# A change to a kernel

A Trainium2 kernel in raw Bass. Each change is traced through the code before it is run; then its result is given, and at the end why.

## The inputs

From the reference program:

~~~python
kernel_name = 'mk_adj_preln_d2_adj_256_c91f43'
~~~

The reference program's inputs, by name, type and shape:

~~~text
x: float32 [16, 1024, 256]
adj: int32 [16, 1024, 1024]
L0_gnn_a_0: float32 [256, 1]
L0_gnn_a_1: float32 [256, 1]
L0_gnn_a_2: float32 [256, 1]
L0_gnn_a_3: float32 [256, 1]
L1_gnn_W: float32 [4, 256, 64]
L1_gnn_a_src: float32 [4, 5, 64]
L1_gnn_a_dst: float32 [4, 5, 64]
L1_gnn_bias: float32 [4, 64]
L1_gnn_ln_gamma: float32 [4, 64]
L1_gnn_ln_beta: float32 [4, 64]
~~~

## The kernel

This version passes the check below. Parts that the changes do not touch are left out, as marked.

~~~python
from contextlib import ExitStack
import concourse.bass as bass
from concourse import mybir
ALU = mybir.AluOpType
ACT = mybir.ActivationFunctionType
F32 = mybir.dt.float32
# ... lines 7 to 12 stand in the diff
R = N // P
C = D // P
K0 = 4
# ... lines 16 to 25 stand in the diff
    def did(self, ins):
        ins.then_inc(self.sem, 1)
        self.n += 1
    def settle(self):
        self.eng.wait_ge(self.sem, self.start + self.n)
def constants(nc, ctx, ins):
    sb = lambda name, shape, dt: ctx.enter_context(nc.sbuf_tensor(name, shape, dt))
    sem = lambda name: ctx.enter_context(nc.semaphore(name))
    k = {
# ... lines 35 to 45 stand in the diff
        sm = lambda name: own.enter_context(nc.semaphore(name))
        attn_rows = tb("attn_rows", [2 * HT, E], F32)
        attn_cols = tb("attn_cols", [E, 2 * HT], F32)
        wT = tb("wT", [E, H, D], F32)
        rows = tb("rows", [1, 3, D], F32)
        ones = tb("ones", [1, P], F32)
        ps_wT = pb("ps_wT", [P, 2, 512])
        ps_wa = pb("ps_wa", [P, C, 2 * HT])
# ... lines 54 to 56 left out
        filled, ident_ready, turned, turned_out, folded, spread = (
            sm(n) for n in ("filled", "ident_ready", "turned", "turned_out", "folded", "spread"))
        block = own.enter_context(nc.Block())
        @block.sync
        def _(sp):
            for h in range(H):
                sp.dma_start(wa[:, :, h * E:(h + 1) * E],
                             ins["L1_gnn_W"][h].rearrange("(c p) e -> p c e", p=P)).then_inc(w_in, 16)
            for k_, name in enumerate(["L0_gnn_a_0", "L0_gnn_a_1", "L0_gnn_a_2", "L0_gnn_a_3"]):
                sp.dma_start(aT[:, :, k_:k_ + 1],
                             ins[name].rearrange("(c p) o -> p c o", p=P),
                             allow_slow_non_contiguous=True).then_inc(w_in, 16)
            sp.wait_ge(w_in, 16 * (H + K0))
        @block.scalar
        def _(act):
            for i, name in enumerate(["L1_gnn_a_src", "L1_gnn_a_dst"]):
                act.dma_start(attn_rows[i * HT:(i + 1) * HT, :],
                              ins[name].rearrange("h t e -> (h t) e")).then_inc(attn_in, 16)
            for i, name in enumerate(["L1_gnn_bias", "L1_gnn_ln_gamma", "L1_gnn_ln_beta"]):
                act.dma_start(rows[:, i, :], ins[name].rearrange("(o h) e -> o (h e)", o=1)).then_inc(rows_in, 16)
            act.wait_ge(rows_in, 48)
# ... lines 78 to 96 stand in the diff
                for c in range(C):
                    last = pe.transpose(ps_wT[0:E, h // 2, (h % 2) * D + c * P:(h % 2) * D + (c + 1) * P],
                                        wa[:, c, h * E:(h + 1) * E], ident[:])
# ... lines 100 to 106 stand in the diff
            pe.wait_ge(turned_out, 2)
            for c in range(C):
                for h in range(H):
                    for s in range(2):
                        col = s * HT + h * T1
                        last = pe.matmul(ps_wa[:, c, col:col + T1], wT[:, h, c * P:(c + 1) * P],
                                         attn_cols[:, col:col + T1], start=True, stop=True)
            last.then_inc(folded, 1)
        @block.vector
        def _(dve):
            dve.wait_ge(turned, 1)
            dve.tensor_copy(wT[:].rearrange("p (a b) d -> p a (b d)", a=2), ps_wT[0:E, :, :]).then_inc(turned_out, 1)
            dve.tensor_copy(attn_cols[:], ps_at[0:E, 0:2 * HT]).then_inc(turned_out, 1)
            dve.wait_ge(spread, 1)
            flat = bgb[:].rearrange("p a d -> p (a d)")
# ... lines 122 to 132 stand in the diff
        sem = lambda name: ctx.enter_context(nc.semaphore("g_" + name))
        xs = sb("xs", [P, R, D], F32)
        hs = sb("hs", [P, R, D], F32)
        hT = sb("hT", [P, C, N], F32)
        stats = sb("stats", [P, R, 6], F32)
        mv = sb("mv", [P, R, 2], F32)
        sd = sb("sd", [P, R], F32)
        rstd = sb("rstd", [P, R], F32)
        shift = sb("shift", [P, R], F32)
        adj_t = sb("adj_t", [P, N], I32)
        masks = sb("masks", [P, T1 + 1, N], U8)
        lhs = sb("lhs", [P, K0, C, P], F32)
        S = sb("S", [P, N], F32)
        tmp = sb("tmp", [P, N], F32)
        probs = sb("probs", [P, N], F32)
        pT = sb("pT", [P, R, P], F32)
        neg = sb("neg", [P, N], F32)
        nm = sb("nm", [P, 1], F32)
        rs = sb("rs", [P, 1], F32)
        rinv = sb("rinv", [P, 1], F32)
        hw = sb("hw", [P, R, WN], F32)
# ... lines 154 to 157 left out
        hst = sb("hst", [P, H, 6], F32)
# ... lines 159 to 164 left out
        x_in, adj_in, masked = sem("x_in"), sem("adj_in"), sem("masked")
        stats_ready, sd_ready, norm_ready, h_ready = sem("stats_ready"), sem("sd_ready"), sem("norm_ready"), sem("h_ready")
        hT_psum, hT_ready = sem("hT_psum"), sem("hT_ready")
        ln_step, t0_step, t1_step = sem("ln_step"), sem("t0_step"), sem("t1_step")
        lhs_ready, e_ready, e_copied, e_used = sem("lhs_ready"), sem("e_ready"), sem("e_copied"), sem("e_used")
        m_ready, p_ready, pt_psum, pt_ready = sem("m_ready"), sem("p_ready"), sem("pt_psum"), sem("pt_ready")
        o_ready, o_used = sem("o_ready"), sem("o_used")
        proj_ready, proj_used, row_ready, row_used = sem("proj_ready"), sem("proj_used"), sem("row_ready"), sem("row_used")
        src_ready, z_ready, z_used = sem("src_ready"), sem("z_ready"), sem("z_used")
# ... lines 174 to 180 stand in the diff
            nc.vector.wait_ge(signal, value)
            nc.vector.memset(idle[:], 0.0)
        def guarded(eng, body):
            if flag is None:
                body()
            else:
                need = eng.value_load(flag, min_val=0, max_val=1)
                with eng.If(need > 0):
                    body()
        @block.sync
        def _(sp):
            def body():
                with sp.Fori(0, B) as b:
                    sp.wait_ge(out_stored, b * (16 * R) + 1)
                    sp.dma_start(xs[:], x[b, :, :].rearrange("(r p) d -> p r d", p=P)).then_inc(x_in, 16)
                    for layer in range(2):
                        with sp.Fori(0, R) as t:
                            sp.wait_ge(masked, b * (2 * R) + layer * R + t + 1)
                            sp.dma_start(adj_t[:], adj[b, bass.ts(t, P), :]).then_inc(adj_in, 16)
                            if layer:
                                sp.wait_ge(out_ready, b * R + t + 1)
# ... lines 202 to 207 stand in the diff
                pe.wait_ge(h_ready, n)
                for r in range(R):
                    for c in range(C):
                        last = pe.transpose(ps_e[:, 2 * c + r // 4, (r % 4) * P:(r % 4 + 1) * P],
                                            hs[:, r, c * P:(c + 1) * P], ident[:])
                last.then_inc(hT_psum, 1)
            def transpose_p():
                for j in range(R):
                    last = pe.transpose(ps_t[:, j // 4, (j % 4) * P:(j % 4 + 1) * P],
# ... lines 217 to 222 stand in the diff
                        n = b * R + t
                        pe.wait_ge(hT_ready, b * 2 + 1)
                        pe.wait_ge(lhs_ready, n + 1)
                        for q in range(K0):
                            pe.wait_ge(e_used, n * K0 + max(q - 1, 0) + 1)
                            for half in range(2):
# ... lines 229 to 232 left out
                            last.then_inc(e_ready, 1)
                        pe.wait_ge(p_ready, n + 1)
                        transpose_p().then_inc(pt_psum, 1)
                        pe.wait_ge(pt_ready, n + 1)
# ... lines 237 to 239 left out
                        last.then_inc(o_ready, 1)
# ... lines 241 to 277 left out
        def _(act):
            def norm(n):
                act.wait_ge(stats_ready, n)
                act.activation(sd[:], mv[:, :, 1], ACT.Sqrt, bias=eps[:, 0:1]).then_inc(sd_ready, 1)
                act.wait_ge(norm_ready, n)
                for r in range(R):
                    last = act.activation(hs[:, r, :], xs[:, r, :], ACT.Relu,
                                          bias=shift[:, r:r + 1], scale=rstd[:, r:r + 1])
                last.then_inc(h_ready, 1)
            def body():
                with act.Fori(0, B) as b:
# ... lines 289 to 309 left out
                    with act.Fori(0, R) as t:
                        act.wait_ge(src_ready, b * R + t + 1)
                        for h in range(H):
                            n = b * (R * H) + t * H + h
                            for q in range(T1):
                                act.wait_ge(z_used, n * T1 + q + 1)
                                col = D + h * T1 + q
                                act.activation(tmp[:], dst[:, h * T1 + q, :], ACT.Identity,
                                               bias=hwt[:, col:col + 1]).then_inc(z_ready, 1)
# ... lines 319 to 328 left out
        def _(dve):
            def norm(n, first):
                s = Steps(dve, ln_step, first)
                for r in range(R):
                    last = dve.bn_stats(stats[:, r, :], xs[:, r, :])
                s.did(last)
                stand(s.sem, s.start + s.n)
                for r in range(R):
                    last = dve.bn_aggr(mv[:, r, :], stats[:, r, :])
                last.then_inc(stats_ready, 1)
                dve.wait_ge(sd_ready, n)
                s.did(dve.reciprocal(rstd[:], sd[:]))
                s.settle()
                dve.scalar_tensor_tensor(shift[:], mv[:, :, 0], -1.0, rstd[:], ALU.mult, ALU.mult).then_inc(norm_ready, 1)
                dve.wait_ge(hT_psum, n)
                for c in range(C):
                    last = dve.tensor_copy(hT[:, c, :], ps_e[:, 2 * c:2 * c + 2, :].rearrange("p a n -> p (a n)"))
                last.then_inc(hT_ready, 1)
                stand(hT_ready, n)
                assert s.n == LN_STEPS
            def body():
# ... lines 350 to 353 left out
                with dve.Fori(0, B) as b:
# ... lines 355 to 392 left out
                    with dve.Fori(0, R) as t:
# ... lines 394 to 429 left out
                        stand(s.sem, s.start + s.n)
# ... lines 431 to 439 left out
                        s.did(last)
                        s.settle()
                        s.did(dve.tensor_tensor(ot[:], ot[:], bgb[:, 1, :], ALU.mult))
                        s.settle()
                        s.did(dve.tensor_tensor(ot[:], ot[:], bgb[:, 2, :], ALU.add))
                        s.settle()
# ... lines 446 to 455 stand in the diff
    import numpy as _np
    import concourse.bacc as _bacc
    from concourse import mybir as _mybir
    from concourse.bass_utils import run_bass_kernel_spmd as _run
    nc = _bacc.Bacc("TRN2", target_bir_lowering=False, num_devices=1)
    arrays, aps = {}, {}
# ... lines 462 to 469 left out
~~~

## The check

Each version is built for the chip and then run in the instruction-level simulator with its race detector on. The run must end, and the outputs must be finite and agree with the reference within bounds. A version can fail by a data race, a semaphore race, a deadlock, NaN or inf, wrong values, a read of memory that it has not written, or a refusal by the build. The simulator fills memory that was never written with NaN and refuses most reads of bytes that still belong to an earlier tile. The race detector takes semaphore waits and drains, with what follows from them, as order. Queue order serves between TensorE's matmuls and transposes, except in the row-tile case below; on another engine it does not order a compute instruction's write after an earlier compute instruction's read, whatever the distance. It also counts as data races, when nothing orders them, two engines on one PSUM bank and 32-partition quadrant, reads included; two matmuls from different row tiles of one tiling mode into one bank and quadrant; and two Pool instructions in which different Q7 cores both read or both write the same 16 partitions, the cores being counted from each operand's start partition. A wait on an engine's compute instruction covers its earlier compute instructions. Most reads of SBUF or PSUM bytes last written under another tensor's name are refused, padding included.

## Change 1, to the kernel above

~~~diff
--- before.py
+++ after.py
@@ -7,6 +7,7 @@
 BF16 = mybir.dt.bfloat16
 I32 = mybir.dt.int32
 U8 = mybir.dt.uint8
+U32 = mybir.dt.uint32
 AX_X = mybir.AxisListType.X
 P = 128
 B, N, D = 16, 1024, 256
@@ -16,10 +17,19 @@
 H, E, T1 = 4, 64, 5
 HT = H * T1
 WN = D + 2 * HT
+WF = D + 2 * H
 LN_EPS = 1e-5
 HEAD_EPS = 1e-6
 SLOPE0, SLOPE1 = 0.2, 0.01
 NEG0, NEG1 = -9000000000000000.0, -1000000000.0
+BIG = 2.0 ** 90
+SPREAD = 60.0
+CAP = 64.0
+UNITS = R * H
+Q_RING = 4
+ADJ_RING = 2
+LIMIT = 2.0 ** 80
+UNIT_PLAN = [(0, 0, 0)] * 3 + [(0, 0, 4)] + [(3, 4, 0)] * 3 + [(3, 2, 2)]
 class Steps:
     def __init__(self, eng, sem, start=0):
         self.eng, self.sem, self.start, self.n = eng, sem, start, 0
@@ -35,11 +45,16 @@
         "ident": sb("ident", [P, P], F32),
         "aT": sb("aT", [P, C, K0], F32),
         "wa": sb("wa", [P, C, WN], F32),
-        "sel": sb("sel", [2 * HT, HT, P], F32),
         "bgb": sb("bgb", [P, 3, D], F32),
         "eps": sb("eps", [P, 2], F32),
+        "identb": sb("identb", [P, P], BF16),
+        "one": sb("one", [P, 1], F32),
+        "half": sb("half", [P, R * H], F32),
+        "pick": sb("pick", [3 * H, H, P], BF16),
+        "wf": sb("wf", [P, C, WF], F32),
     }
-    ident, aT, wa, sel, bgb, eps = (k[n] for n in ("ident", "aT", "wa", "sel", "bgb", "eps"))
+    identb, one, half, pick, wf = (k[n] for n in ("identb", "one", "half", "pick", "wf"))
+    ident, aT, wa, bgb, eps = (k[n] for n in ("ident", "aT", "wa", "bgb", "eps"))
     with ExitStack() as own:
         tb = lambda name, shape, dt: own.enter_context(nc.sbuf_tensor(name, shape, dt))
         pb = lambda name, shape: own.enter_context(nc.psum_tensor(name, shape, F32))
@@ -78,19 +93,24 @@
         @block.gpsimd
         def _(pool):
             pool.memset(ident[:], 0.0).then_inc(filled, 1)
-            pool.memset(sel[:], 0.0).then_inc(filled, 1)
             pool.memset(ones[:], 1.0).then_inc(filled, 1)
             pool.memset(eps[:, 0:1], LN_EPS).then_inc(filled, 1)
             pool.memset(eps[:, 1:2], HEAD_EPS).then_inc(filled, 1)
-            pool.wait_ge(filled, 5)
+            pool.memset(one[:], 1.0).then_inc(filled, 1)
+            pool.memset(half[:], -0.5).then_inc(filled, 1)
+            pool.memset(pick[:], 0.0).then_inc(filled, 1)
+            pool.wait_ge(filled, 7)
             pool.affine_select(out=ident[:], in_=ident[:], compare_op=ALU.not_equal, fill=1.0, base=0,
                                pattern=[[-1, P]], channel_multiplier=1).then_inc(ident_ready, 1)
-            pool.affine_select(out=sel[:], in_=sel[:], compare_op=ALU.not_equal, fill=1.0, base=-HT,
-                               pattern=[[-1, HT], [0, P]], channel_multiplier=1).then_inc(ident_ready, 1)
-            pool.wait_ge(ident_ready, 2)
+            pool.wait_ge(ident_ready, 1)
+            pool.tensor_copy(identb[:], ident[:]).then_inc(ident_ready, 1)
+            for part in range(3):
+                pool.affine_select(out=pick[:], in_=pick[:], compare_op=ALU.not_equal, fill=1.0, base=-part * H,
+                                   pattern=[[-1, H], [0, P]], channel_multiplier=1).then_inc(ident_ready, 1)
+                pool.wait_ge(ident_ready, 3 + part)
         @block.tensor
         def _(pe):
-            pe.wait_ge(ident_ready, 2)
+            pe.wait_ge(ident_ready, 1)
             pe.wait_ge(w_in, 16 * (H + K0))
             pe.wait_ge(attn_in, 32)
             for h in range(H):
@@ -100,7 +120,7 @@
             last = pe.transpose(ps_at[0:E, 0:2 * HT], attn_rows[:], ident[0:2 * HT, 0:2 * HT])
             last.then_inc(turned, 1)
             pe.wait_ge(rows_in, 48)
-            pe.wait_ge(filled, 5)
+            pe.wait_ge(filled, 7)
             flat = rows[:, :, :].rearrange("p a d -> p (a d)")
             pe.matmul(ps_rows[:, 0, :], ones[:], flat[:, 0:512], start=True, stop=True)
             pe.matmul(ps_rows[:, 1, 0:D], ones[:], flat[:, 512:768], start=True, stop=True).then_inc(spread, 1)
@@ -122,11 +142,16 @@
             dve.tensor_copy(flat[:, 0:512], ps_rows[:, 0, :])
             dve.tensor_copy(flat[:, 512:768], ps_rows[:, 1, 0:D])
             dve.wait_ge(folded, 1)
-            dve.tensor_copy(wa[:, :, D:WN], ps_wa[:])
+            dve.tensor_copy(wa[:, :, D:WN], ps_wa[:]).then_inc(folded, 1)
+            dve.wait_ge(folded, 2)
+            dve.tensor_copy(wf[:, :, 0:D], wa[:, :, 0:D])
+            for s in range(2):
+                dve.tensor_copy(wf[:, :, D + s * H:D + (s + 1) * H],
+                                wa[:, :, D + s * HT:D + (s + 1) * HT].rearrange("p c (h t) -> p c h t", h=H)[:, :, :, 0])
     return k
 def general_path(nc, k, ins, out, flag):
     x, adj = ins["x"], ins["adj"]
-    ident, aT, wa, sel, bgb, eps = (k[n] for n in ("ident", "aT", "wa", "sel", "bgb", "eps"))
+    ident, aT, wa, bgb, eps = (k[n] for n in ("ident", "aT", "wa", "bgb", "eps"))
     with ExitStack() as ctx:
         sb = lambda name, shape, dt: ctx.enter_context(nc.sbuf_tensor("g_" + name, shape, dt))
         pb = lambda name, shape: ctx.enter_context(nc.psum_tensor("g_" + name, shape, F32))
@@ -174,7 +199,9 @@
         m1_ready, p1_ready, pt1_psum, pt1_ready, o1_ready, o1_used = (
             sem(n) for n in ("m1_ready", "p1_ready", "pt1_psum", "pt1_ready", "o1_ready", "o1_used"))
         hst_ready, hsd_ready, out_ready, out_stored = sem("hst_ready"), sem("hsd_ready"), sem("out_ready"), sem("out_stored")
+        sel = sb("sel", [2 * HT, HT, P], F32)
         idle = sb("idle", [P, 1], F32)
+        sel_zero, sel_ready = sem("sel_zero"), sem("sel_ready")
         neg_ready = sem("neg_ready")
         block = ctx.enter_context(nc.Block())
         def stand(signal, value):
@@ -202,6 +229,14 @@
                                 sp.dma_start(out[b, bass.ts(t, P), :], ot[:]).then_inc(out_stored, 16)
                 sp.wait_ge(out_stored, 16 * R * B + 1)
             guarded(sp, body)
+        @block.gpsimd
+        def _(pool):
+            def body():
+                pool.memset(sel[:], 0.0).then_inc(sel_zero, 1)
+                pool.wait_ge(sel_zero, 1)
+                pool.affine_select(out=sel[:], in_=sel[:], compare_op=ALU.not_equal, fill=1.0, base=-HT,
+                                   pattern=[[-1, HT], [0, P]], channel_multiplier=1).then_inc(sel_ready, 1)
+            guarded(pool, body)
         @block.tensor
         def _(pe):
             def transpose_h(n):
@@ -217,6 +252,7 @@
                                         probs[:, j * P:(j + 1) * P], ident[:])
                 return last
             def body():
+                pe.wait_ge(sel_ready, 1)
                 with pe.Fori(0, B) as b:
                     transpose_h(b * 2 + 1)
                     with pe.Fori(0, R) as t:
@@ -446,10 +482,541 @@
                         dve.tensor_tensor(ot[:], ot[:], xs[:, bass.ts(t, 1), :].rearrange("p a d -> p (a d)"), ALU.add).then_inc(out_ready, 1)
                         assert s.n == T1_STEPS
             guarded(dve, body)
+def need(eng, signal, value):
+    if not isinstance(value, int) or value > 0:
+        eng.wait_ge(signal, value)
+def plain_path(nc, k, ins, out, flag):
+    x, adj = ins["x"], ins["adj"]
+    ident, identb, aT, wf, bgb, eps, one, half, pick = (
+        k[n] for n in ("ident", "identb", "aT", "wf", "bgb", "eps", "one", "half", "pick"))
+    with ExitStack() as ctx:
+        sb = lambda name, shape, dt=F32: ctx.enter_context(nc.sbuf_tensor("f_" + name, shape, dt))
+        pb = lambda name, shape, dt=F32: ctx.enter_context(nc.psum_tensor("f_" + name, shape, dt))
+        xs = [sb(f"xs{i}", [P, R, D]) for i in range(2)]
+        hs = [sb(f"hs{i}", [P, R, D]) for i in range(2)]
+        hT = sb("hT", [P, C, N])
+        ahT = sb("ahT", [P, C, N])
+        adj_t = [sb(f"adj{i}", [P, N], I32) for i in range(ADJ_RING)]
+        off = [sb(f"off{i}", [P, N], BF16) for i in range(ADJ_RING)]
+        mT = [sb(f"mT{i}", [P, R, N], BF16) for i in range(2)]
+        pos = sb("pos", [P, N])
+        ps = [sb(f"ps{i}", [P, N]) for i in range(2)]
+        rs = [sb(f"rs{i}", [P, 1]) for i in range(2)]
+        rinv = sb("rinv", [P, 1])
+        nm = sb("nm", [P, R])
+        pT = sb("pT", [P, R, P])
+        stats0, mv0, var0, rstd0, shift0 = sb("stats0", [P, R, 6]), sb("mv0", [P, R, 2]), sb("var0", [P, R]), sb("rstd0", [P, R]), sb("shift0", [P, R])
+        stats1, mv1, var1, rstd1, shift1 = sb("stats1", [P, R, 6]), sb("mv1", [P, R, 2]), sb("var1", [P, R]), sb("rstd1", [P, R]), sb("shift1", [P, R])
+        h1 = sb("h1", [P, R, D])
+        h1T = sb("h1T", [P, C, N])
+        hw = sb("hw", [P, R, WF])
+        hb = sb("hb", [P, R, H, E + 1])
+        ends = sb("ends", [P, 2 * H])
+        all_ends = sb("all_ends", [P, 2 * H])
+        argb, argu, argc = sb("argb", [P, R, H]), sb("argu", [P, R, H]), sb("argc", [P, R, H])
+        V, U, rest = sb("V", [P, R, H]), sb("U", [P, R, H]), sb("rest", [P, 2, R, H])
+        parts = sb("parts", [P, R, 3, H], BF16)
+        uT = sb("uT", [3 * H, N], BF16)
+        ub = [sb(f"ub{h}", [P, N]) for h in range(H)]
+        qs = [sb(f"qs{i}", [P, N]) for i in range(Q_RING)]
+        ninv = sb("ninv", [P, R])
+        y = sb("y", [P, R, D])
+        hst = sb("hst", [P, R * H, 6])
+        hsum, hdif, hm2, hsq, hvar, hve, hrstd = (sb(n, [P, R * H]) for n in ("hsum", "hdif", "hm2", "hsq", "hvar", "hve", "hrstd"))
+        xb = sb("xb", [P, R, D])
+        idle = sb("idle", [P, 1])
+        idle_p = sb("idle_p", [P, 1])
+        worst = sb("worst", [P, B])
+        spread = sb("spread", [P, B, H])
+        good = sb("good", [P, B * (H + 1)])
+        bad = sb("bad", [P, 2])
+        e_ps = pb("e_ps", [P, 2, 512])
+        t_ps = pb("t_ps", [P, 2, 512])
+        o_ps = pb("o_ps", [P, 512])
+        m_ps = pb("m_ps", [P, N], BF16)
+        n_ps = pb("n_ps", [P, 2, 512])
+        flat = lambda a: a.rearrange("p a n -> p (a n)")
+        num = lambda: n_ps[:, :, 0:4 * (E + 1)].rearrange("p a (r e) -> p a r e", r=4)
+        S = {n: ctx.enter_context(nc.semaphore("f_" + n)) for n in (
+            "x_in adj0_in adj1_in out_stored "
+            "e_ready mt_psum pt_psum o_ready hT_psum h1T_psum pj_ready ut_psum ub_psum unit_done "
+            "pos_ready mt_ready p_ready pt_ready h0_ready h1_ready hT_ready h1T_ready hw_ready ex_ready ut_ready ub_ready "
+            "t_ready x1_ready x1_step ln1_step st0_ready st1_ready sh0_ready sh1_ready ahT_ready ends_ready arg_ready parts_ready "
+            "q_ready head_step head_done y_ready hvar_ready yn_ready tail_step arg_step ln_step worst_ready good_step "
+            "off_ready var0_ready rstd0_ready var1_ready rstd1_ready all_ready hbias_ready hb_ready xb_ready "
+            "hve_ready hrstd_ready yg_ready out_ready bad_ready").split()}
+        block = ctx.enter_context(nc.Block())
+        def passes(eng, one_pass):
+            one_pass(0, 0, True, False, False, True)
+            one_pass(1, 1, True, True, False, True)
+            last = B - 2 if B % 2 == 0 else B - 1
+            if last > 2:
+                with eng.Fori(2, last, 2) as g:
+                    one_pass(g, 0, True, True, True, True)
+                    one_pass(g + 1, 1, True, True, True, True)
+            for g in range(max(last, 2), B + 2):
+                one_pass(g, g % 2, g < B, g <= B, True, g + 1 < B)
+        @block.sync
+        def _(sp):
+            def load_x(g, p):
+                need(sp, S["xb_ready"], g - 1)
+                need(sp, S["h1_ready"], g - 1)
+                sp.dma_start(xs[p][:], x[g, :, :].rearrange("(r p) d -> p r d", p=P)).then_inc(S["x_in"], 16)
+            def one_pass(g, p, do0, do1, do2, more):
+                for r in range(R):
+                    n = g * R + r
+                    if do0:
+                        need(sp, S["off_ready"], n - ADJ_RING + 1)
+                        sp.dma_start(adj_t[r % ADJ_RING][:], adj[g, r * P:(r + 1) * P, :]).then_inc(S[f"adj{r % ADJ_RING}_in"], 16)
+                    if r == 6 and more:
+                        load_x(g + 1, 1 - p)
+                    if r == 6 and do2:
+                        need(sp, S["out_ready"], g - 1)
+                        sp.dma_start(out[g - 2, :, :].rearrange("(r p) d -> p r d", p=P), y[:]).then_inc(S["out_stored"], 16)
+            load_x(0, 0)
+            passes(sp, one_pass)
+            sp.wait_ge(S["out_stored"], 16 * B)
+        @block.tensor
+        def _(pe):
+            def turn_h(g, p, c):
+                if c == 0:
+                    need(pe, S["h0_ready"], g + 1)
+                    need(pe, S["t_ready"], g * R)
+                else:
+                    need(pe, S["hT_ready"], g * C + 1)
+                for r in range(R):
+                    last = pe.transpose(e_ps[:, r // 4, (r % 4) * P:(r % 4 + 1) * P], hs[p][:, r, c * P:(c + 1) * P], ident[:])
+                last.then_inc(S["hT_psum"], 1)
+            def scores(g, p, r):
+                n = g * R + r
+                if r == 0:
+                    need(pe, S["hT_ready"], g * C + C)
+                    need(pe, S["ahT_ready"], g * C + C)
+                need(pe, S["t_ready"], n)
+                for half_ in range(2):
+                    cols = slice(half_ * 512, (half_ + 1) * 512)
+                    for c in range(C):
+                        pe.matmul(e_ps[:, half_, :], ahT[:, c, r * P:(r + 1) * P], hT[:, c, cols], start=(c == 0), stop=False)
+                    if half_ == 0:
+                        need(pe, S["off_ready"], n + 1)
+                    last = pe.matmul(e_ps[:, half_, :], identb[:], off[r % ADJ_RING][:, cols], start=False, stop=True)
+                last.then_inc(S["e_ready"], 1)
+                need(pe, S["mt_ready"], n)
+                if r == 4:
+                    need(pe, S["ut_ready"], g)
+                for j in range(R):
+                    last = pe.transpose(m_ps[:, j * P:(j + 1) * P], off[r % ADJ_RING][:, j * P:(j + 1) * P], identb[:])
+                last.then_inc(S["mt_psum"], 1)
+            def turn_p(m, r):
+                need(pe, S["p_ready"], m + 1)
+                need(pe, S["pt_ready"], m)
+                for j in range(R):
+                    last = pe.transpose(t_ps[:, j // 4, (j % 4) * P:(j % 4 + 1) * P], ps[r % 2][:, j * P:(j + 1) * P], ident[:])
+                last.then_inc(S["pt_psum"], 1)
+            def sum0(m, p):
+                need(pe, S["pt_ready"], m + 1)
+                need(pe, S["x1_ready"], m)
+                for j in range(R):
+                    last = pe.matmul(o_ps[:, 0:D], pT[:, j, :], hs[p][:, j, :], start=(j == 0), stop=(j == R - 1))
+                last.then_inc(S["o_ready"], 1)
+            def turn_h1(g, c):
+                if c == 0:
+                    need(pe, S["h1_ready"], g + 1)
+                    need(pe, S["head_done"], g * H)
+                else:
+                    need(pe, S["h1T_ready"], g * C + 1)
+                for r in range(R):
+                    last = pe.transpose(n_ps[:, r // 4, (r % 4) * P:(r % 4 + 1) * P], h1[:, r, c * P:(c + 1) * P], ident[:])
+                last.then_inc(S["h1T_psum"], 1)
+            def project(g):
+                need(pe, S["h1T_ready"], g * C + C)
+                for r in range(R):
+                    if r >= 2:
+                        need(pe, S["hw_ready"], g * R + r - 1)
+                    for c in range(C):
+                        last = pe.matmul(n_ps[:, r % 2, 0:WF], h1T[:, c, r * P:(r + 1) * P], wf[:, c, :],
+                                         start=(c == 0), stop=(c == C - 1))
+                    last.then_inc(S["pj_ready"], 1)
+            def spread_u(g, n):
+                need(pe, S["mt_ready"], n)
+                need(pe, S["parts_ready"], g + 1)
+                for r in range(R):
+                    last = pe.transpose(m_ps[0:3 * H, r * P:(r + 1) * P], parts[:, r, :, :].rearrange("p k h -> p (k h)"), identb[:])
+                last.then_inc(S["ut_psum"], 1)
+                need(pe, S["ut_ready"], g + 1)
+                need(pe, S["hw_ready"], g * R + R)
+                for h in range(H):
+                    if h:
+                        need(pe, S["ub_ready"], g * H + h)
+                    for half_ in range(2):
+                        last = pe.matmul(n_ps[:, half_, :], pick[:, h, :], uT[:, half_ * 512:(half_ + 1) * 512], start=True, stop=True)
+                    last.then_inc(S["ub_psum"], 1)
+            def unit(g, u):
+                h, j = u // R, u % R
+                need(pe, S["q_ready"], g * UNITS + u + 1)
+                if u == 0:
+                    need(pe, S["hb_ready"], g + 1)
+                    need(pe, S["ub_ready"], g * H + H)
+                if j == 0 and h:
+                    need(pe, S["head_done"], g * H + h)
+                for i in range(R):
+                    last = pe.matmul(num()[:, i // 4, i % 4, :], qs[u % Q_RING][:, i * P:(i + 1) * P], hb[:, j, h, :],
+                                     start=(j == 0 and i % 4 == 0), stop=(j == R - 1), skip_group_check=True)
+                last.then_inc(S["unit_done"], 1)
+            def one_pass(g, p, do0, do1, do2, more):
+                todo = list(range(UNITS)) if do1 else []
+                for r in range(R):
+                    n = g * R + r
+                    batch = UNIT_PLAN[r]
+                    if do0:
+                        scores(g, p, r)
+                    if do1 and r == 2:
+                        turn_h1(g - 1, 0)
+                    for _ in range(batch[0]):
+                        if todo: unit(g - 1, todo.pop(0))
+                    before = (do0 and r > 0) or (do1 and r == 0)
+                    if before:
+                        turn_p(n - 1, r - 1 if r else R - 1)
+                    if do1 and r == 2:
+                        turn_h1(g - 1, 1)
+                    for _ in range(batch[1]):
+                        if todo: unit(g - 1, todo.pop(0))
+                    if before:
+                        sum0(n - 1, p if r else 1 - p)
+                    if do1 and r == 2:
+                        project(g - 1)
+                    if do1 and r == 3:
+                        spread_u(g - 1, n + 1 if do0 else B * R)
+                    for _ in range(batch[2]):
+                        if todo: unit(g - 1, todo.pop(0))
+                assert not todo or not do1, todo
+                if more:
+                    turn_h(g + 1, 1 - p, 0)
+                    turn_h(g + 1, 1 - p, 1)
+            turn_h(0, 0, 0)
+            turn_h(0, 0, 1)
+            passes(pe, one_pass)
+        @block.scalar
+        def _(act):
+            def norm(g, xt, ht, shift_sig, done, rstd, shift, out_free, free_value):
+                need(act, shift_sig, g + 1)
+                need(act, out_free, free_value)
+                for r in range(R):
+                    last = act.activation(ht[:, r, :], xt[:, r, :], ACT.Relu, bias=shift[:, r:r + 1], scale=rstd[:, r:r + 1])
+                last.then_inc(done, 1)
+            def norm0(g, p):
+                norm(g, xs[p], hs[p], S["sh0_ready"], S["h0_ready"], rstd0, shift0, S["o_ready"], g * R - R)
+            def copy_hT(g, c):
+                need(act, S["hT_psum"], g * C + c + 1)
+                act.activation(hT[:, c, :], flat(e_ps[:]), ACT.Copy).then_inc(S["hT_ready"], 1)
+            def positive(n):
+                need(act, S["e_ready"], n + 1)
+                need(act, S["t_ready"], n)
+                act.activation(pos[:], flat(e_ps[:]), ACT.Relu, scale=4.0).then_inc(S["pos_ready"], 1)
+            def copy_pT(m):
+                need(act, S["pt_psum"], m + 1)
+                need(act, S["o_ready"], m)
+                act.activation(pT[:].rearrange("p j i -> p (j i)"), flat(t_ps[:]), ACT.Copy).then_inc(S["pt_ready"], 1)
+            def copy_mT(g, p, r):
+                need(act, S["mt_psum"], g * R + r + 1)
+                if r == 0:
+                    need(act, S["q_ready"], (g - 1) * UNITS)
+                act.activation(mT[p][:, :, r * P:(r + 1) * P], m_ps[:].rearrange("p (j i) -> p j i", j=R), ACT.Identity,
+                               bias=one[:], scale=1.0 / BIG).then_inc(S["mt_ready"], 1)
+            def exponent(n, r):
+                need(act, S["t_ready"], n + 1)
+                need(act, S["x1_ready"], n - 1)
+                act.activation(ps[r % 2][:], ps[r % 2][:], ACT.Exp, bias=nm[:, r:r + 1], scale=-1.0,
+                               accum_out=rs[r % 2][:]).then_inc(S["p_ready"], 1)
+            def copy_h1T(g, c):
+                need(act, S["h1T_psum"], g * C + c + 1)
+                act.activation(h1T[:, c, :], flat(n_ps[:]), ACT.Copy).then_inc(S["h1T_ready"], 1)
+            def copy_hw(g):
+                need(act, S["y_ready"], g)
+                need(act, S["hbias_ready"], g)
+                for r in range(R):
+                    need(act, S["pj_ready"], g * R + r + 1)
+                    act.activation(hw[:, r, :], n_ps[:, r % 2, 0:WF], ACT.Copy).then_inc(S["hw_ready"], 1)
+            def factors(g):
+                need(act, S["arg_ready"], g + 1)
+                need(act, S["unit_done"], g * UNITS)
+                act.activation(U[:], argc[:], ACT.Exp).then_inc(S["ex_ready"], 1)
+                act.activation(hb[:, :, :, E], argb[:], ACT.Exp).then_inc(S["ex_ready"], 1)
+                act.activation(V[:], argb[:], ACT.Exp, scale=-(1.0 - SLOPE1)).then_inc(S["ex_ready"], 1)
+            def copy_u(g):
+                need(act, S["ut_psum"], g + 1)
+                need(act, S["q_ready"], g * UNITS)
+                act.activation(uT[:], m_ps[0:3 * H, :], ACT.Copy).then_inc(S["ut_ready"], 1)
+                for h in range(H):
+                    need(act, S["ub_psum"], g * H + h + 1)
+                    act.activation(ub[h][:], flat(n_ps[:]), ACT.Copy).then_inc(S["ub_ready"], 1)
+            def one_pass(g, p, do0, do1, do2, more):
+                for r in range(R):
+                    n = g * R + r
+                    if do0:
+                        positive(n)
+                    if do1 and r == 2:
+                        copy_h1T(g - 1, 0)
+                    if do0:
+                        copy_mT(g, p, r)
+                    if (do0 and r > 0) or (do1 and r == 0):
+                        copy_pT(n - 1)
+                    if do1 and r == 2:
+                        copy_h1T(g - 1, 1)
+                    if do0:
+                        exponent(n, r)
+                    if do1 and r == 0:
+                        norm(g - 1, xs[1 - p], h1, S["sh1_ready"], S["h1_ready"], rstd1, shift1, S["h1T_psum"], (g - 1) * C)
+                    if do1 and r == 2:
+                        copy_hw(g - 1)
+                    if do1 and r == 3:
+                        factors(g - 1)
+                        copy_u(g - 1)
+                    if r == 5 and more:
+                        norm0(g + 1, 1 - p)
+                if more:
+                    copy_hT(g + 1, 0)
+                    copy_hT(g + 1, 1)
+            norm0(0, 0)
+            copy_hT(0, 0)
+            copy_hT(0, 1)
+            passes(act, one_pass)
+        @block.vector
+        def _(dve):
+            def stand(signal, value):
+                if isinstance(value, int):
+                    need(dve, signal, value)
+                else:
+                    dve.wait_ge(signal, value)
+                    dve.memset(idle[:], 0.0)
+            def stats(g, mvx, stx, rstd, shift, st_sig, rstd_sig, sh_sig, step, value):
+                stand(step, value)
+                for r in range(R):
+                    last = dve.bn_aggr(mvx[:, r, :], stx[:, r, :])
+                last.then_inc(st_sig, 1)
+                need(dve, rstd_sig, g + 1)
+                dve.scalar_tensor_tensor(shift[:], mvx[:, :, 0], -1.0, rstd[:], ALU.mult, ALU.mult).then_inc(sh_sig, 1)
+            def stats0_(g, p):
+                need(dve, S["x_in"], g * 16 + 16)
+                need(dve, S["h0_ready"], g)
+                for r in range(R):
+                    last = dve.bn_stats(stats0[:, r, :], xs[p][:, r, :])
+                last.then_inc(S["ln_step"], 1)
+                stats(g, mv0, stats0, rstd0, shift0, S["st0_ready"], S["rstd0_ready"], S["sh0_ready"], S["ln_step"], g + 1)
+            def scale_hT(g, c):
+                need(dve, S["hT_ready"], g * C + c + 1)
+                dve.tensor_scalar(ahT[:, c, :], hT[:, c, :], aT[:, c, 0:1], None, ALU.mult).then_inc(S["ahT_ready"], 1)
+            def leaky(n, r):
+                need(dve, S["pt_psum"], n - 1)
+                stand(S["pos_ready"], n + 1)
+                dve.tensor_tensor_reduce(ps[r % 2][:], flat(e_ps[:]), pos[:], -SLOPE0, 3.0e38, ALU.add, ALU.min,
+                                         nm[:, r:r + 1]).then_inc(S["t_ready"], 1)
+            def add0(m, p, r):
+                need(dve, S["p_ready"], m + 1)
+                dve.reciprocal(rinv[:], rs[r % 2][:]).then_inc(S["x1_step"], 1)
+                need(dve, S["o_ready"], m + 1)
+                need(dve, S["x1_step"], m + 1)
+                dve.scalar_tensor_tensor(xs[p][:, r, :], o_ps[:, 0:D], rinv[:], xs[p][:, r, :], ALU.mult, ALU.add)\
+                    .then_inc(S["x1_ready"], 1)
+                need(dve, S["x1_ready"], m + 1)
+                dve.bn_stats(stats1[:, r, :], xs[p][:, r, :]).then_inc(S["ln1_step"], 1)
+            def arguments(g):
+                need(dve, S["hw_ready"], g * R + R)
+                d = hw[:, :, D + H:WF]
+                dve.tensor_reduce(ends[:, 0:H], d.rearrange("p r h -> p h r"), AX_X, ALU.max)
+                dve.tensor_reduce(ends[:, H:2 * H], d.rearrange("p r h -> p h r"), AX_X, ALU.min, negate=True).then_inc(S["ends_ready"], 1)
+                need(dve, S["all_ready"], g + 1)
+                top = all_ends[:, 0:H].unsqueeze(1).broadcast_to([P, R, H])
+                dve.tensor_tensor(spread[:, bass.ds(g, 1), :].rearrange("p o h -> p (o h)"), all_ends[:, 0:H], all_ends[:, H:2 * H], ALU.add)\
+                    .then_inc(S["good_step"], 1)
+                dve.tensor_tensor(argb[:], d, top, ALU.subtract)
+                dve.tensor_tensor(argu[:], hw[:, :, D:D + H], top, ALU.add).then_inc(S["arg_step"], 1)
+                need(dve, S["arg_step"], g * 5 + 1)
+                dve.tensor_scalar(argc[:], argu[:], 1.0 - SLOPE1, CAP, ALU.mult, ALU.min).then_inc(S["arg_ready"], 1)
+            def split_u(g):
+                need(dve, S["ex_ready"], g * 3 + 3)
+                dve.tensor_copy(parts[:, :, 0, :], U[:]).then_inc(S["arg_step"], 1)
+                need(dve, S["arg_step"], g * 5 + 2)
+                dve.tensor_tensor(rest[:, 0], U[:], parts[:, :, 0, :], ALU.subtract).then_inc(S["arg_step"], 1)
+                need(dve, S["arg_step"], g * 5 + 3)
+                dve.tensor_copy(parts[:, :, 1, :], rest[:, 0]).then_inc(S["arg_step"], 1)
+                need(dve, S["arg_step"], g * 5 + 4)
+                dve.tensor_tensor(rest[:, 1], rest[:, 0], parts[:, :, 1, :], ALU.subtract).then_inc(S["arg_step"], 1)
+                need(dve, S["arg_step"], g * 5 + 5)
+                dve.tensor_copy(parts[:, :, 2, :], rest[:, 1]).then_inc(S["parts_ready"], 1)
+            def weigh(g, p, u):
+                h, j = u // R, u % R
+                if j == 0:
+                    need(dve, S["ub_ready"], g * H + h + 1)
+                if u == 0:
+                    need(dve, S["mt_ready"], g * R + R)
+                need(dve, S["unit_done"], g * UNITS + u - Q_RING + 1)
+                dve.scalar_tensor_tensor(qs[u % Q_RING][:], ub[h][:], V[:, j, h:h + 1], mT[p][:, j, :], ALU.max, ALU.mult)\
+                    .then_inc(S["q_ready"], 1)
+            def head(g, h):
+                need(dve, S["unit_done"], g * UNITS + (h + 1) * R)
+                dve.reciprocal(ninv[:].rearrange("p (a r) -> p a r", a=2), num()[:, :, :, E]).then_inc(S["head_step"], 1)
+                if h == 0:
+                    need(dve, S["out_stored"], g * 16)
+                need(dve, S["head_step"], g * H + h + 1)
+                dve.tensor_tensor(y[:, :, h * E:(h + 1) * E].rearrange("p (a r) e -> p a r e", a=2), num()[:, :, :, 0:E],
+                                  ninv[:].rearrange("p (a r) -> p a r", a=2).unsqueeze(3).broadcast_to([P, 2, 4, E]), ALU.mult)\
+                    .then_inc(S["head_done"], 1)
+            def add1(g):
+                need(dve, S["head_done"], g * H + H)
+                dve.scalar_tensor_tensor(y[:], y[:], 0.0, hw[:, :, 0:D], ALU.max, ALU.add).then_inc(S["y_ready"], 1)
+            def tail_stats(g):
+                need(dve, S["y_ready"], g + 1)
+                for i in range(R * H):
+                    last = dve.bn_stats(hst[:, i, :], y[:, i // H, (i % H) * E:(i % H + 1) * E])
+                last.then_inc(S["tail_step"], 1)
+                need(dve, S["tail_step"], g * 4 + 1)
+                dve.tensor_tensor(hsum[:], hst[:, :, 1], hst[:, :, 4], ALU.add)
+                dve.tensor_tensor(hdif[:], hst[:, :, 1], hst[:, :, 4], ALU.subtract)
+                dve.tensor_tensor(hm2[:], hst[:, :, 2], hst[:, :, 5], ALU.add).then_inc(S["tail_step"], 1)
+                need(dve, S["tail_step"], g * 4 + 2)
+                dve.scalar_tensor_tensor(hsq[:], hdif[:], 0.25, hdif[:], ALU.mult, ALU.mult).then_inc(S["tail_step"], 1)
+                need(dve, S["tail_step"], g * 4 + 3)
+                dve.scalar_tensor_tensor(hvar[:], hm2[:], 1.0 / E, hsq[:], ALU.mult, ALU.add).then_inc(S["hvar_ready"], 1)
+            def tail_norm(g):
+                wide = lambda a: a[:].unsqueeze(2).broadcast_to([P, R * H, E])
+                ye = y[:].rearrange("p r (h e) -> p (r h) e", h=H)
+                dve.scalar_tensor_tensor(ye, wide(hsum), -0.5, ye, ALU.mult, ALU.add).then_inc(S["tail_step"], 1)
+                need(dve, S["hrstd_ready"], g + 1)
+                need(dve, S["tail_step"], g * 4 + 4)
+                dve.tensor_tensor(ye, ye, wide(hrstd), ALU.mult).then_inc(S["yn_ready"], 1)
+            def one_pass(g, p, do0, do1, do2, more):
+                todo = list(range(UNITS)) if do1 else []
+                heads = []
+                def units(count):
+                    for _ in range(count):
+                        if not todo:
+                            return
+                        u = todo.pop(0)
+                        weigh(g - 1, 1 - p, u)
+                        if u % R == 1 and u > R:
+                            head(g - 1, u // R - 1)
+                for r in range(R):
+                    n = g * R + r
+                    batch = UNIT_PLAN[r]
+                    if do0:
+                        leaky(n, r)
+                    units(batch[0])
+                    if (do0 and r > 0) or (do1 and r == 0):
+                        add0(n - 1, p if r else 1 - p, r - 1 if r else R - 1)
+                    if do1 and r == 0:
+                        need(dve, S["h1_ready"], g - 1)
+                        stats(g - 1, mv1, stats1, rstd1, shift1, S["st1_ready"], S["rstd1_ready"], S["sh1_ready"], S["ln1_step"], g * R)
+                    if do2 and r == 0:
+                        tail_stats(g - 2)
+                    if do2 and r == 1:
+                        tail_norm(g - 2)
+                    if do1 and r == 2:
+                        arguments(g - 1)
+                    if do1 and r == 3:
+                        split_u(g - 1)
+                    units(batch[1])
+                    if r == 4 and more:
+                        stats0_(g + 1, 1 - p)
+                    units(batch[2])
+                if do0:
+                    stand(S["t_ready"], g * R + R)
+                    dve.tensor_reduce(worst[:, bass.ds(g, 1)], nm[:], AX_X, ALU.max, apply_absolute_value=True)\
+                        .then_inc(S["worst_ready"], 1)
+                if do1:
+                    head(g - 1, H - 1)
+                    add1(g - 1)
+                if more:
+                    scale_hT(g + 1, 0)
+                    scale_hT(g + 1, 1)
+            stats0_(0, 0)
+            scale_hT(0, 0)
+            scale_hT(0, 1)
+            passes(dve, one_pass)
+            dve.wait_ge(S["worst_ready"], B)
+            dve.wait_ge(S["good_step"], B)
+            dve.tensor_scalar(good[:, 0:B], worst[:], LIMIT, None, ALU.is_lt)
+            dve.tensor_scalar(good[:, B:], spread[:].rearrange("p g h -> p (g h)"), SPREAD, None, ALU.is_le).then_inc(S["good_step"], 1)
+            dve.wait_ge(S["good_step"], B + 1)
+            dve.tensor_reduce(bad[:, 0:1], good[:], AX_X, ALU.min).then_inc(S["good_step"], 1)
+            dve.wait_ge(S["good_step"], B + 2)
+            dve.tensor_scalar(bad[:, 0:1], bad[:, 0:1], -1.0, 1.0, ALU.mult, ALU.add).then_inc(S["good_step"], 1)
+            dve.wait_ge(S["bad_ready"], 1)
+            dve.tensor_copy(flag, bad[0:1, 1:2])
+        @block.gpsimd
+        def _(pool):
+            def stand(signal, value):
+                if isinstance(value, int):
+                    need(pool, signal, value)
+                else:
+                    pool.wait_ge(signal, value)
+                    pool.tensor_tensor(idle_p[:], one[:], one[:], ALU.add)
+            def inverse_root(g, var, eps_col, signal, ve, ve_ready, out_, ready, n):
+                need(pool, signal, g + 1)
+                pool.tensor_tensor(ve[:], var, eps[:, eps_col:eps_col + 1].broadcast_to([P, n]), ALU.add).then_inc(ve_ready, 1)
+                need(pool, ve_ready, g + 1)
+                pool.tensor_tensor(out_[:], ve[:], half[:, 0:n], ALU.pow).then_inc(ready, 1)
+            def root0(g):
+                inverse_root(g, mv0[:, :, 1], 0, S["st0_ready"], var0, S["var0_ready"], rstd0, S["rstd0_ready"], R)
+            def missing(n, g, r):
+                need(pool, S["mt_psum"], n - ADJ_RING + 1)
+                stand(S[f"adj{r % ADJ_RING}_in"], g * (16 * R // ADJ_RING) + (r // ADJ_RING + 1) * 16)
+                pool.tensor_scalar(off[r % ADJ_RING][:], adj_t[r % ADJ_RING][:].bitcast(U32), BIG, -BIG, ALU.mult, ALU.add)\
+                    .then_inc(S["off_ready"], 1)
+            by_head = lambda a: a.rearrange("p r (h e) -> p r h e", h=H)
+            over_rows = lambda i: bgb[:, i, :].unsqueeze(1).broadcast_to([P, R, D])
+            def ends_all(g):
+                stand(S["ends_ready"], g + 1)
+                pool.partition_all_reduce(all_ends[:], ends[:], P, bass.bass_isa.ReduceOp.max).then_inc(S["all_ready"], 1)
+            def add_bias(g):
+                need(pool, S["unit_done"], g * UNITS)
+                need(pool, S["hw_ready"], g * R + R)
+                pool.tensor_tensor(hb[:, :, :, 0:E], by_head(hw[:, :, 0:D]), by_head(over_rows(0)), ALU.add).then_inc(S["hbias_ready"], 1)
+            def weigh_h(g):
+                need(pool, S["ex_ready"], g * 3 + 2)
+                need(pool, S["hbias_ready"], g + 1)
+                pool.tensor_tensor(hb[:, :, :, 0:E], hb[:, :, :, 0:E], hb[:, :, :, E:E + 1].broadcast_to([P, R, H, E]), ALU.mult)\
+                    .then_inc(S["hb_ready"], 1)
+            def residual(g, p):
+                need(pool, S["out_ready"], g)
+                need(pool, S["x1_ready"], g * R + R)
+                pool.tensor_tensor(xb[:], xs[p][:], over_rows(2), ALU.add).then_inc(S["xb_ready"], 1)
+            def tail(g):
+                need(pool, S["yn_ready"], g + 1)
+                pool.tensor_tensor(y[:], y[:], over_rows(1), ALU.mult).then_inc(S["yg_ready"], 1)
+                need(pool, S["yg_ready"], g + 1)
+                need(pool, S["xb_ready"], g + 1)
+                pool.tensor_tensor(y[:], y[:], xb[:], ALU.add).then_inc(S["out_ready"], 1)
+            def one_pass(g, p, do0, do1, do2, more):
+                for r in range(R):
+                    n = g * R + r
+                    if do0 and (r + 1 < R or more):
+                        missing(n + 1, g if r + 1 < R else g + 1, (r + 1) % R)
+                    if do1 and r == 0:
+                        inverse_root(g - 1, mv1[:, :, 1], 0, S["st1_ready"], var1, S["var1_ready"], rstd1, S["rstd1_ready"], R)
+                    if do2 and r == 0:
+                        inverse_root(g - 2, hvar[:], 1, S["hvar_ready"], hve, S["hve_ready"], hrstd, S["hrstd_ready"], R * H)
+                    if do2 and r == 1:
+                        tail(g - 2)
+                    if do1 and r == 2:
+                        ends_all(g - 1)
+                        add_bias(g - 1)
+                    if do1 and r == 3:
+                        weigh_h(g - 1)
+                        residual(g - 1, 1 - p)
+                    if more and r == 4:
+                        root0(g + 1)
+            root0(0)
+            missing(0, 0, 0)
+            passes(pool, one_pass)
+            pool.wait_ge(S["good_step"], B + 3)
+            pool.partition_all_reduce(bad[:, 1:2], bad[:, 0:1], P, bass.bass_isa.ReduceOp.max).then_inc(S["bad_ready"], 1)
 def program(nc, ins, out):
     with ExitStack() as ctx:
         k = constants(nc, ctx, ins)
-        general_path(nc, k, ins, out, None)
+        flag = ctx.enter_context(nc.sbuf_tensor("flag", [1, 1], I32))[:]
+        plain_path(nc, k, ins, out, flag)
+        general_path(nc, k, ins, out, flag)
 _INS = ["x", "adj", "L0_gnn_a_0", "L0_gnn_a_1", "L0_gnn_a_2", "L0_gnn_a_3", "L1_gnn_W", "L1_gnn_a_src",
         "L1_gnn_a_dst", "L1_gnn_bias", "L1_gnn_ln_gamma", "L1_gnn_ln_beta"]
 def kernel(**inputs):
~~~

### Trace

1. Hunks in order.
 - Constants: U32, WF = 256+8 = 264, BIG, ring sizes, UNITS = 32, UNIT_PLAN.
 - `constants`: `sel` leaves. `identb`, `one`, `half`, `pick`, `wf` enter. The `filled` target goes from 5 to 7, and `ident_ready` runs to 5.
 - PE preamble: waits become `ident_ready` 1 and `filled` 7.
 - DVE preamble: `folded` gains a second increment, then three copies fill `wf`.
 - `general_path`: own `sel`, semaphores `sel_zero` and `sel_ready`, a guarded Pool body, and a PE wait.
 - New `plain_path`: five engine programs, 63 semaphores, and PSUM tensors `e_ps`, `t_ps`, `o_ps`, `m_ps`, `n_ps`.
 - `program`: `flag`, then the plain path, then the guarded general path.

2. Constants on Pool. The memsets that increment `filled` are ident, ones, two eps columns, one, half and pick. That is seven, matching `wait_ge(filled, 7)`. `ident_ready` goes 1 (ident), 2 (identb), then 3, 4, 5 for the `pick` parts, each followed by `pool.wait_ge(ident_ready, 3 + part)`. Each in-place select of `pick` is therefore ordered. The predicate p - 4·part - h gives a one exactly on rows h, 4+h and 8+h, which is the intended three-part sum.

3. Does PE's weaker `ident_ready` 1 expose anything? PE in this block uses only `ident` and `ones`; `ones` is under `filled` 7. On DVE, `folded` reaches 2 only after DVE's own copy, which follows its wait for PE's increment, so the two increments are ordered. `wa[:, :, 0:D]` arrives by DMA; DVE's wait on `turned` follows PE's wait on `w_in`. Closed.

4. Removed `sel`. The general path writes it under `g_sel` on Pool, with `sel_zero` between memset and select, and PE waits `sel_ready` before its loop. Its first reader therefore has a writer under that name.

5. SBUF bytes per partition.
 - Constants: 512+32+2368+3072+8+256+4+128+1024+2112 = 9516.
 - Large plain tensors: xs 16384, hs 16384, hT and ahT 16384, adj 8192, off 4096, mT 32768, pos 4096, ps 8192, pT 4096, h1 and h1T 16384, hw 8448, hb 8320, uT 2048, ub 16384, qs 16384, y 8192, xb 8192. These sum to 194944.
 - Small ones: rs 8, rinv 4, nm 32, both stats groups 704, ends 64, args 384, V, U and rest 512, parts 192, ninv 32, hst 768, seven h-tensors 896, idle 8, worst 64, spread 256, good 320, bad 8. These sum to 4252.
 - With the 4-byte flag the total is 208716. The usable space is about 208 KiB, so about 4 KB remains for alignment.

 PSUM takes 2+2+1+1+2 = 8 banks (`m_ps` is 1024 bf16 = 2 KiB). Both fit.

6. Layer-0 algebra. off = adj·BIG - BIG is 0 or -BIG, added to `e_ps` through `identb`. DVE forms -0.2·(e + relu(4e)), which is minus the leaky value, and its minimum is minus the row maximum. ACT takes exp(-t + nm). The masked entries go to zero. This agrees with the intent for adj of 0 or 1.

7. Pass 0 hand-offs. `positive(n)` waits e_ready n+1 and t_ready n; `leaky` waits pos_ready n+1, so ACT and DVE do not meet on the `e_ps` banks. PE waits t_ready n before overwriting `e_ps`. `missing` for row n waits mt_psum n-1, so row n-2's transposes, and the earlier score matmuls of that slot, are finished before `off` is rewritten. Adj DMA n waits off_ready n-1, so each ring semaphore has one DMA in flight. For x, `load_x(1)` at r = 6 follows off_ready 5; Pool issued `root0(0)` before those, and that waits st0_ready behind x_in 16. No two x loads overlap.

8. Does pass 0 run through its `add0`? With do1 false, `todo` is empty on PE and DVE. At r = 1, PE runs scores(1), turn_p(0), sum0(0); DVE runs leaky(1), add0(0). `add0(0)` waits o_ready 1, given by sum0(0), which needs only pT and x1_ready 0. It proceeds.

9. Can `stats0_(g+1)` on DVE at r = 4 starve? It needs the x load that SP issues in its r = 6 trip, behind off_ready 8g+5. That is row 4's mask, which Pool makes at r = 3 from mt_psum 8g+3. None of that sits behind DVE's r = 4 statistics. This loop is open.

10. Do the unit batches on PE and DVE agree with the layer-0 steps around them? Pass 1 has do0 and do1 true. UNIT_PLAN rows 0 to 2 give nothing, row 3 gives (0,0,4), row 4 gives (3,4,0). The total is 4+21+7 = 32, matching UNITS. At r = 3 both engines put units 0 to 3 in the third batch, after sum0 and add0, so that trip is consistent.

11. Trip r = 4 of pass 1, n = 12. PE's order is scores(12); units 4, 5, 6; turn_p(11); units 7, 8, 9, 10 from `for _ in range(batch[1])`; only then `sum0(n - 1, ...)`, row 11. DVE's order is leaky(12); `units(batch[0])`, weighing 4, 5, 6; `add0(n - 1, ...)`, row 11; then `units(batch[1])`, weighing 7 to 10.

12. The waits with numbers, g-1 = 0. PE's unit 7 begins `need(pe, S["q_ready"], g * UNITS + u + 1)`, so q_ready 8. The only increment of `q_ready` is in `weigh`; after unit 6 it stands at 7. The eighth comes from weigh 7, behind add0(11) in DVE's program. add0(11) has `need(dve, S["o_ready"], m + 1)`, so o_ready 12. `o_ready` is raised once per `sum0`; after rows 0 to 10 it is 11, and the twelfth is sum0(11), behind PE unit 7. PE waits for DVE's q_ready 8, and DVE waits for PE's o_ready 12.

13. Could anything break that cycle? `weigh` is called only from DVE's `units`, and both `todo` lists start at 0 and pop through the same plan, so DVE is not ahead. A semaphore wait at the head of an engine's program holds what follows. The Trainium skill lets TensorE pull weight loads ahead of matmuls, but matmuls start and complete in program order, and unit 7 is behind an explicit wait in any case. ACT and Pool increment neither semaphore. The ring wait is not involved: weigh 7 needs only unit_done 4. The cycle holds on every schedule.

14. Remaining places. A similar crossing exists at unit 24: PE waits head_done 3 in r = 6, while DVE's head 2 follows weigh 25 in r = 7, behind leaky(7), which needs PE's scores(7). That would block too if reached. The flag logic (1 minus the smallest `good`) is consistent, and the general path is never reached.

15. Weighing. Steps 2 to 9 show no race, space or legality failure in the parts met earlier. Some operand forms, such as Pool `pow` and the `tensor_tensor_reduce` with a minimum, rest on builder behaviour not shown. The crossing of `units(batch[1])` with `sum0` and `add0` is certain in the second pass, at row 4, so the run is expected to stop with PE and DVE waiting on each other.

Verdict before the run: it deadlocks (chance of passing: 4 in 100).

### Result

The version deadlocked.

~~~text
DeadlockException: Deadlock detected!
simulate(): machine quiescent with 39 timeline(s) still parked — deadlock:
  core 0 I-1033: parked on SemWait { wait: SyncWait { sync_type: semaphore, id: 147, ant_name: Some("f_q_ready"), wait_mode: sem_ge_imm, wait_value: Some(8), wait_reg: None }, receive_overhead_ns: 29 }
  core 0 I-4918: parked on SemWait { wait: SyncWait { sync_type: semaphore, id: 113, ant_name: Some("f_e_ready"), wait_mode: sem_ge_imm, wait_value: Some(14), wait_reg: None }, receive_overhead_ns: 4 }
  core 0 I-5944: parked on SemWait { wait: SyncWait { sync_type: semaphore, id: 116, ant_name: Some("f_o_ready"), wait_mode: sem_ge_imm, wait_value: Some(12), wait_reg: None }, receive_overhead_ns: 11 }
  core 0 I-7740: parked on SemWait { wait: SyncWait { sync_type: semaphore, id: 139, ant_name: Some("f_st0_ready"), wait_mode: sem_ge_imm, wait_value: Some(3), wait_reg: None }, receive_overhead_ns: 35 }
[cut]
~~~

## Trying a fix

Step 12 found this fault: `f_q_ready` 8 is PE at unit 7, and `f_o_ready` 12 is DVE in `add0(11)`. ACT's `f_e_ready` 14 and Pool's `f_st0_ready` 3 are followers. Step 14's crossing at unit 24 needs a cure too.

~~~diff
--- before.py
+++ after.py
@@ -30,5 +30,5 @@
 ADJ_RING = 2
 LIMIT = 2.0 ** 80
-UNIT_PLAN = [(0, 0, 0)] * 3 + [(0, 0, 4)] + [(3, 4, 0)] * 3 + [(3, 2, 2)]
+UNIT_PLAN = [(0, 0, 0)] * 3 + [(0, 0, 4)] + [(3, 4, 0)] * 2 + [(3, 3, 0)] + [(4, 2, 2)]
 class Steps:
     def __init__(self, eng, sem, start=0):
@@ -902,5 +902,5 @@
                     if do0:
                         leaky(n, r)
-                    units(batch[0])
+                    units(batch[0] + batch[1])
                     if (do0 and r > 0) or (do1 and r == 0):
                         add0(n - 1, p if r else 1 - p, r - 1 if r else R - 1)
@@ -916,5 +916,4 @@
                     if do1 and r == 3:
                         split_u(g - 1)
-                    units(batch[1])
                     if r == 4 and more:
                         stats0_(g + 1, 1 - p)
~~~

DVE now weighs units 7 to 10 before `add0(11)`, matching PE's units before `sum0(11)`. The plan still totals 32, and unit 24 moves to row 7 beside weigh 25, whose head 2 it needs. Heads 0 and 1 stay within one batch. No tile or semaphore is added. The remaining risk is a fault in passes never reached: the tail, the runtime loop and the flag. The waits there close when recounted, so passing is more likely than not. Chance of passing: 77 in 100.

The patched version failed with a data race.

~~~text
RaceCondition: Single-core race (core 0)
WRITE(f_idle_p) without proper synchronization with prior op WRITE(f_idle_p) which is Pool instruction #60, but this WRITE is only synchronized with Pool instructions through #58.
Prior Instruction I-7794 :  PL TensorTensor wait:S[f_adj1_in]>=R[Pool_tmp_7780] out=[dt.float32@f_idle_p_set:[[1, 128], [1, 1]]] in=[dt.float32@one_set:[[1, 128], [1, 1]], dt.float32@one_set:[[1, 128], [1, 1]]] op=AluOpType.add 
Current Instruction I-7797 :  PL TensorTensor wait:S[f_ends_ready]>=R[Pool_Pool_passes_fori_7752_i_snap_7755] out=[dt.float32@f_idle_p_set:[[1, 128], [1, 1]]] in=[dt.float32@one_set:[[1, 128], [1, 1]], dt.float32@one_set:[[1, 128], [1, 1]]] op=AluOpType.add 
~~~

### A second try, on top of the first

The deadlock is gone and a race it hid now shows. The message names two Pool writes of `f_idle_p`: I-7794, the idle add of `missing` behind `adj1_in`, and I-7797, that of `ends_all` behind `ends_ready`. In the `Fori` passes `stand` writes one shared column each time. At r = 2, `missing(n + 1, ...)` makes the first write and `ends_all` the second, with no wait on the first between, so Pool is synchronized only through #58. The added `pool.tensor_tensor(idle_p[:], ...)` set it off. `ends_all` to the next `missing`, and the masks at r = 3 and r = 4, have the same slip: `mt_psum` n-1 reaches row n-2 only. A repair can order each write or give it bytes of its own. One column per row plus one for `ends_all` serves every site.

~~~diff
--- before.py
+++ after.py
@@ -526,5 +526,5 @@
         xb = sb("xb", [P, R, D])
         idle = sb("idle", [P, 1])
-        idle_p = sb("idle_p", [P, 1])
+        idle_p = sb("idle_p", [P, R + 1])
         worst = sb("worst", [P, B])
         spread = sb("spread", [P, B, H])
@@ -945,10 +945,10 @@
         @block.gpsimd
         def _(pool):
-            def stand(signal, value):
+            def stand(signal, value, slot):
                 if isinstance(value, int):
                     need(pool, signal, value)
                 else:
                     pool.wait_ge(signal, value)
-                    pool.tensor_tensor(idle_p[:], one[:], one[:], ALU.add)
+                    pool.tensor_tensor(idle_p[:, slot:slot + 1], one[:], one[:], ALU.add)
             def inverse_root(g, var, eps_col, signal, ve, ve_ready, out_, ready, n):
                 need(pool, signal, g + 1)
@@ -960,5 +960,5 @@
             def missing(n, g, r):
                 need(pool, S["mt_psum"], n - ADJ_RING + 1)
-                stand(S[f"adj{r % ADJ_RING}_in"], g * (16 * R // ADJ_RING) + (r // ADJ_RING + 1) * 16)
+                stand(S[f"adj{r % ADJ_RING}_in"], g * (16 * R // ADJ_RING) + (r // ADJ_RING + 1) * 16, r)
                 pool.tensor_scalar(off[r % ADJ_RING][:], adj_t[r % ADJ_RING][:].bitcast(U32), BIG, -BIG, ALU.mult, ALU.add)\
                     .then_inc(S["off_ready"], 1)
@@ -966,5 +966,5 @@
             over_rows = lambda i: bgb[:, i, :].unsqueeze(1).broadcast_to([P, R, D])
             def ends_all(g):
-                stand(S["ends_ready"], g + 1)
+                stand(S["ends_ready"], g + 1, R)
                 pool.partition_all_reduce(all_ends[:], ends[:], P, bass.bass_isa.ReduceOp.max).then_inc(S["all_ready"], 1)
             def add_bias(g):
~~~

Each column is rewritten only one pass later. By then `mt_psum` covers a mask that Pool made after the old write, and `ends_ready` follows DVE's wait on the earlier `all_ready`. The waits stay on the same instructions, so no new blocking arises. The tile grows by 32 bytes per partition, within the about 4 KB that step 5 leaves. The remaining risk is a further race later in the loop or a value fault in the tail; the printed waits close there. Chance of passing: 77 in 100.

The patched version passed the check.

The run confirms both repairs together. The deadlock is cured: DVE weighs what PE needs before waiting for PE. It gives up an earlier `add0` in rows 4 to 7 and moves one unit to row 7; that plan hunk was not tested alone. The column split separates writes that nothing reads, for 32 bytes per partition; it removes the race that the check reports and changes no output. The first try's "The waits there close when recounted" was false for `idle_p`. The patched version was not run on a chip.

## Why change 1 failed

The rule that decides the deadlock comes from the code: each engine meets its waits in program order, and each of these two semaphores has one incrementing engine. A chip would hang too. Before the change there was no plain path, so no shared unit plan to cross.

The second fault has its own rule. By the check, two Pool writes of the same bytes need a wait or a drain that covers the first one. A wait covers an instruction only if it rests on that instruction or on a later one of its engine. The added `stand` waited for its input, not always for its own last write; nothing reads `idle_p`, so no value depended on which write came last.

The trace in hindsight. The forecast was right. Steps 11 to 13 decided it.

Step 3's "uses only `ident` and `ones`" holds for Pool's constants alone: PE also reads `wa`, `attn_rows` and `rows`, under `w_in`, `attn_in` and `rows_in`. Step 14's "leaky(7)" and "scores(7)" name the row within the pass; in the second pass the running number is 15. The patched version lacks the crossing at unit 24, since `UNIT_PLAN` now puts units 24 to 27 in row 7's first batch, so PE starts unit 24 after that row's scores.

Step 15 kept its "no race" to the parts met earlier. The race on `idle_p` lies in the `Fori` passes, which the deadlock kept out of reach, and the trace did not follow Pool's `stand` there.

The passing run settles step 15's doubt about the operand forms that ran, and the outputs met the check's bounds.

To carry over. When a change interleaves two stages on several engines from one shared plan, write out each engine's order over all the trips of a pass and check that no batch waits on an increment which the other engine issues only after a step that itself waits on something the batch's own engine issues after that batch. Then look in the loop for scratch bytes that are written more than once, by one site or several, and check that each write is ordered after the last one.
